# A change to a kernel

A Trainium2 kernel in Tile for eight cores. Each change is traced through the code before it is run; then its result is given, and at the end why.

## The inputs

From the reference program:

~~~python
kernel_name = 'mk_seq_preln_d1_jaxref_r4_71f852'
_drawn_inputs = setup_float32
def setup_float32(seed: int=0):
    np.random.seed(seed)
    _w = jnp.asarray
    def _L0_attn_setup():
        import jax, jax.numpy as jnp
        import numpy as np
        D_MODEL = 256
        N_HEADS = 16
        D_K = D_MODEL // N_HEADS
        SEQ = 1024
        BATCH = 2
        LOCAL_WINDOW = 128
        SCALE = 1.0 / float(np.sqrt(D_K))
        INIT = 1.0 / float(np.sqrt(D_MODEL))
        def _local_mask(seq_len: int) -> jnp.ndarray:
            i = jnp.arange(seq_len)[:, None]
            j = jnp.arange(seq_len)[None, :]
            return (j <= i) & (j >= i - LOCAL_WINDOW)
        key = jax.random.key(0)
        ks = jax.random.split(key, 9)
        mk = lambda k: jax.random.normal(k, (D_MODEL, D_MODEL), dtype=jnp.float32) * INIT
        return {'x': jax.random.normal(ks[0], (BATCH, SEQ, D_MODEL), dtype=jnp.float32), 'Wq': mk(ks[1]), 'bq': jnp.zeros((D_MODEL,), jnp.float32), 'Wk': mk(ks[2]), 'bk': jnp.zeros((D_MODEL,), jnp.float32), 'Wv': mk(ks[3]), 'bv': jnp.zeros((D_MODEL,), jnp.float32), 'Wo': mk(ks[4]), 'bo': jnp.zeros((D_MODEL,), jnp.float32)}
    _L0_attn_in = _L0_attn_setup()
    def _L0_ffn_setup():
        import jax, jax.numpy as jnp
        import numpy as np
        key = jax.random.key(0)
        kx, kw = jax.random.split(key)
        x = jax.random.normal(kx, (32, 1024, 256), dtype=jnp.float32)
        weight = jax.random.normal(kw, (256, 256), dtype=jnp.float32) * 0.01
        return {'x': x, 'weight': weight}
    _L0_ffn_in = _L0_ffn_setup()
    _d = {'L0_attn_x': _L0_attn_in['x'], 'L0_attn_Wq': _L0_attn_in['Wq'], 'L0_attn_bq': _L0_attn_in['bq'], 'L0_attn_Wk': _L0_attn_in['Wk'], 'L0_attn_bk': _L0_attn_in['bk'], 'L0_attn_Wv': _L0_attn_in['Wv'], 'L0_attn_bv': _L0_attn_in['bv'], 'L0_attn_Wo': _L0_attn_in['Wo'], 'L0_attn_bo': _L0_attn_in['bo'], 'L0_ffn_weight': _L0_ffn_in['weight']}
    _x0 = _d['L0_attn_x']
    _d['L0_attn_x'] = jax.random.normal(jax.random.fold_in(jax.random.key(0), 1), (8, 1024, 256), dtype=_x0.dtype)
    del _x0
    return _d
def setup_float32(seed=0):
    import zlib
    import numpy as np
    out = dict(_drawn_inputs(seed))
    spreads = {'L0_attn_bq': (0.0, 0.539),
     'L0_attn_bk': (0.0, 0.8),
     'L0_attn_bv': (0.0, 0.1),
     'L0_attn_bo': (0.0, 0.1)}
    factors = {}
    for name, (base, spread) in spreads.items():
        noise = np.random.default_rng([zlib.crc32(name.encode()), seed]).standard_normal(out[name].shape)
        drawn = base * np.exp(spread * noise) if base else spread * noise
        out[name] = jnp.asarray(drawn.astype(out[name].dtype))
    for name, factor in factors.items():
        out[name] = (out[name] * factor).astype(out[name].dtype)
    return out
def setup_inputs():
    return {k: jnp.asarray(v).astype(jnp.bfloat16) for k, v in setup_float32(0).items()}
~~~

## The kernel

This version passes the check below.

~~~python
import contextlib
from concourse import mybir, bass
import concourse.tile as tile
from concourse.libnrt import (
    TRN2_NUM_CORES_PER_NODE,
    PhysicalAddress,
    get_dma_mask_from_physical,
    logical_to_physical_core_id,
)
from concourse.kernels.custom_comms.operand import DstId, remote_transfer
F32 = mybir.dt.float32
BF16 = mybir.dt.bfloat16
ALU = mybir.AluOpType
ACTF = mybir.ActivationFunctionType
AX = mybir.AxisListType
PS = bass.MemoryType.PSUM
S = 1024
D = 256
H = 16
NT = 8
EPS_LN = 1e-5
EPS_ATT = 1e-9
SCALE = 0.25
CHUNKS = [(0, 2), (2, 2), (4, 1), (5, 1), (6, 1), (7, 1)]
LAG = 3
R_MIN = 1e-25
R_MAX = 1e25
NWARM = 12
NHOT = 0
SWITCH = 2
HOT = {0: 1, 1: 1, 2: 3, 3: 3, 4: 3}
def input_shard_spec():
    return {"L0_attn_x": (("core_a", "core_b", "hbm"), None, None)}
def kernel(tc, ins, outs):
    nc = tc.nc
    x = ins["L0_attn_x"]
    out = outs[0]
    pid = nc.sync.partition_id()
    with (
        tc.sbuf_pool(name="const", bufs=1) as cp,
        tc.sbuf_pool(name="work", bufs=2) as wp,
        tc.tile_pool(name="ps_s", bufs=2, space=PS) as ps_s,
        tc.tile_pool(name="ps_c", bufs=2, space=PS) as ps_c,
        tc.tile_pool(name="ps_m", bufs=2, space=PS) as ps_m,
    ):
        x_sb = cp.tile([128, NT, D], BF16, name="x_sb")
        xr = x[0].rearrange("(t p) d -> p t d", p=128)
        wsrc = {"q": "L0_attn_Wq", "k": "L0_attn_Wk", "v": "L0_attn_Wv", "o": "L0_attn_Wo", "f": "L0_ffn_weight"}
        w_sb = {n: cp.tile([128, 2, D], BF16, name=f"w{n}_sb") for n in wsrc}
        def loadw(eng, n):
            eng.dma_start(out=w_sb[n][:], in_=ins[wsrc[n]].rearrange("(c p) i -> p c i", p=128))
        junk = cp.tile([128, 256], BF16, name="junk")
        nc.vector.memset(junk[:], 0.0)
        brows = {n: cp.tile([128, D], BF16, name=f"b{n}row") for n in "qkv"}
        for n in "kqv":
            nc.vector.memset(brows[n][:], 0.0)
        bo = cp.tile([2, D], BF16, name="bo")
        def loadb(n):
            nc.sync.dma_start(out=brows[n][0:1], in_=ins[f"L0_attn_b{n}"].rearrange("(o d) -> o d", o=1))
        nc.sync.dma_start(out=x_sb[:, 0:2], in_=xr[:, 0:2])
        loadw(nc.scalar, "q")
        loadw(nc.scalar, "k")
        nc.sync.dma_start(out=x_sb[:, 2:4], in_=xr[:, 2:4])
        loadb("q")
        loadb("k")
        loadw(nc.sync, "v")
        nc.sync.dma_start(out=x_sb[:, 4:8], in_=xr[:, 4:8])
        loadw(nc.sync, "o")
        loadb("v")
        nc.sync.dma_start(out=bo[:], in_=ins["L0_attn_bo"].rearrange("(o d) -> o d", o=1).broadcast_to([2, D]))
        loadw(nc.sync, "f")
        prs = [cp.tile([128, 2, 2, 256], BF16, name=f"pr{i}") for i in range(6)]
        prl = [cp.tile([128, 2, 2, 2, 128], BF16, name=f"prl{i}") for i in range(2)]
        nc.scalar.preload_act_table_set("natural_log_exp_and_others")
        eps_c = cp.tile([128, 1], F32, name="eps_c")
        nc.vector.memset(eps_c[:], EPS_LN)
        ident = cp.tile([128, 128], BF16, name="ident")
        nc.gpsimd.memset(ident[:], 1.0)
        nc.gpsimd.affine_select(out=ident[:], in_=ident[:], pattern=[[-1, 128]], compare_op=ALU.is_equal,
                                fill=0.0, base=0, channel_multiplier=1)
        hm = cp.tile([128, 2], F32, name="hm")
        nc.vector.memset(hm[:, 0:1], 0.0)
        for r in range(4):
            nc.vector.memset(hm[32 * r:32 * r + 16, 0:1], 1.0)
        nc.vector.tensor_scalar(out=hm[:, 1:2], in0=hm[:, 0:1], scalar1=-1.0, scalar2=1.0, op0=ALU.mult, op1=ALU.add)
        ones_r = cp.tile([128, 256], BF16, name="ones_r")
        nc.vector.memset(ones_r[:], 1.0)
        nsel = cp.tile([2, 1], F32, name="nsel")
        nc.vector.memset(nsel[:], -1.0)
        nc.vector.memset(nsel[0:1, :], 0.0)
        ones_c = cp.tile([128, 1], BF16, name="ones_c")
        nc.vector.memset(ones_c[:], 1.0)
        xn = cp.tile([128, NT, D], BF16, name="xn")
        xnT = cp.tile([128, 2, S], BF16, name="xnT")
        st = cp.tile([128, NT, 6], F32, name="st1")
        mv = cp.tile([128, NT, 2], F32, name="mv1")
        rs = cp.tile([128, NT], F32, name="rs1")
        def ln_stats(src, t0, n, st, mv):
            for t in range(t0, t0 + n):
                nc.vector.bn_stats(out=st[:, t], in_=src(t))
                nc.vector.bn_aggr(out=mv[:, t], in_=st[:, t])
        def ln_rstd(t0, n, mv, rs):
            lg = wp.tile([128, n], F32, name="lg", tag=f"lg{n}")
            nc.scalar.activation(out=lg[:], in_=mv[:, t0:t0 + n, 1], func=ACTF.Ln, bias=eps_c[:], scale=1.0)
            nc.scalar.activation(out=rs[:, t0:t0 + n], in_=lg[:], func=ACTF.Exp, scale=-0.5)
        def ln_norm(src, dst, t, mv, rs):
            nc.vector.tensor_scalar(out=dst(t), in0=src(t), scalar1=mv[:, t, 0:1], scalar2=rs[:, t:t + 1],
                                    op0=ALU.subtract, op1=ALU.mult)
        xs_ = lambda t: x_sb[:, t]
        xn_ = lambda t: xn[:, t]
        wT = {}
        w_src = dict(w_sb)
        def make_wT(n, eng=None):
            t = cp.tile([128, 2, D], BF16, name=f"w{n}T")
            p = ps_m.tile([128, 2, D], BF16, name="pmb", tag="pm")
            for ic in range(2):
                for oc in range(2):
                    nc.tensor.transpose(p[:, ic, oc * 128:(oc + 1) * 128],
                                        w_src[n][:, oc, ic * 128:(ic + 1) * 128], ident[:])
            if eng is None:
                nc.scalar.copy(out=t[:], in_=p[:])
            else:
                eng.tensor_copy(t[:], p[:])
            wT[n] = t
        qT = cp.tile([128, 2, S], BF16, name="qT")
        kraw = cp.tile([128, 4, 2, 256], BF16, name="kraw")
        kTz = cp.tile([128, 2, 16, 2, 64], BF16, name="kTz")
        vbd = cp.tile([128, 16, 8, 34], BF16, name="vbd")
        bcolb = cp.tile([128, 2], BF16, name="bcolb")
        def ph_stats(p):
            ln_stats(xs_, 2 * p, 2, st, mv)
        def ph_rstd(p):
            ln_rstd(2 * p, 2, mv, rs)
        def ph_norm(p):
            for t in (2 * p, 2 * p + 1):
                ln_norm(xs_, xn_, t, mv, rs)
        def ph_T(p):
            ps = ps_m.tile([128, 2, D], BF16, name="pmb", tag="pm")
            for t in (2 * p, 2 * p + 1):
                for ic in range(2):
                    nc.tensor.transpose(ps[:, ic, (t - 2 * p) * 128:(t - 2 * p + 1) * 128],
                                        xn[:, t, ic * 128:(ic + 1) * 128], ident[:])
            nc.scalar.copy(out=xnT[:, :, p * 256:(p + 1) * 256], in_=ps[:])
        def proj(n, p):
            ps = ps_m.tile([128, 2, 256], F32, name="pm", tag="pm")
            for oc in range(2):
                for ic in range(2):
                    nc.tensor.matmul(ps[:, oc], wT[n][:, ic, oc * 128:(oc + 1) * 128],
                                     xnT[:, ic, p * 256:(p + 1) * 256], start=ic == 0, stop=False)
                nc.tensor.matmul(ps[:, oc], brows[n][:, oc * 128:(oc + 1) * 128], ones_r[:],
                                 start=False, stop=True)
            return ps
        def ph_q(p):
            nc.scalar.copy(out=qT[:, :, p * 256:(p + 1) * 256], in_=proj("q", p)[:])
        def ph_k(p):
            nc.scalar.copy(out=kraw[:, p], in_=proj("k", p)[:])
        def ph_kmask(p):
            for s in range(2):
                nc.vector.tensor_scalar(out=kTz[:, :, 4 * p:4 * p + 4, s, :],
                                        in0=kraw[:, p].rearrange("p o (k c) -> p o k c", c=64),
                                        scalar1=hm[:, s:s + 1], scalar2=None, op0=ALU.mult)
        def ph_v(p):
            ps = ps_m.tile([128, 4, 128], F32, name="pm", tag="pm")
            for kk in range(4):
                kap = 4 * p + kk
                for ic in range(2):
                    for s in range(2):
                        rhs = wT["v"][:, ic].rearrange("p (a s d) -> p a s d", s=2, d=16)[:, :, s, :]
                        nc.tensor.matmul(ps[64 * s:64 * s + 64, kk].rearrange("p (a d) -> p a d", d=16),
                                         xnT[:, ic, kap * 64:kap * 64 + 64], rhs, start=ic == 0, stop=ic == 1,
                                         skip_group_check=True)
            pv_ = ps[:].rearrange("p k (a d) -> p k a d", d=16)
            for s in range(2):
                dst = vbd[64 * s:64 * s + 64, 4 * p:4 * p + 4, :, 17 * s:17 * s + 16]
                if p >= 2:
                    nc.scalar.copy(out=dst, in_=pv_[64 * s:64 * s + 64])
                else:
                    nc.vector.tensor_copy(dst, pv_[64 * s:64 * s + 64])
        stack = contextlib.ExitStack()
        stack.enter_context(tc.manual_schedule(engines={mybir.EngineType.PE, mybir.EngineType.DVE,
                                                        mybir.EngineType.Activation, mybir.EngineType.Pool}))
        hot = ps_s.tile([128, 2, 512], F32, name="sc", tag="sc")
        for i in range(NWARM):
            nc.tensor.matmul(hot[:, i % 2, 0:256], junk[:, 0:128], junk[:], start=True, stop=True)
        tri = cp.tile([128, 2, 128], BF16, name="tri")
        msk = cp.tile([128, 2, 64], BF16, name="msk")
        ph_stats(0)
        ph_rstd(0)
        make_wT("q")
        make_wT("k")
        def fill(n):
            for i in range(n):
                nc.tensor.matmul(hot[:, i % 2, 0:256], junk[:, 0:128], junk[:], start=True, stop=True)
        nc.gpsimd.memset(tri[:], 1.0)
        nc.gpsimd.affine_select(out=tri[:, 0], in_=tri[:, 0], pattern=[[1, 128]], compare_op=ALU.is_ge,
                                fill=0.0, base=0, channel_multiplier=-1)
        nc.gpsimd.affine_select(out=tri[:, 1], in_=tri[:, 1], pattern=[[-1, 128]], compare_op=ALU.is_ge,
                                fill=0.0, base=0, channel_multiplier=1)
        for i, pr in enumerate(prs):
            z = 192 if i % 2 == 0 else 0
            nc.gpsimd.memset(pr[:, :, :, z:z + 64], 0.0)
        def vbd_blank(p):
            ks = slice(4 * p, 4 * p + 4)
            nc.gpsimd.memset(vbd[:, ks], 0.0)
            nc.gpsimd.memset(vbd[0:64, ks, :, 16:17], 1.0)
            nc.gpsimd.memset(vbd[64:128, ks, :, 33:34], 1.0)
        vbd_blank(0)
        vbd_blank(1)
        fill(4)
        ph_norm(0)
        ph_stats(1)
        ph_T(0)
        ph_rstd(1)
        fill(5)
        ph_k(0)
        ph_norm(1)
        ph_q(0)
        ph_kmask(0)
        ph_T(1)
        fill(3)
        for s in range(2):
            nc.vector.tensor_copy(msk[64 * s:64 * s + 64], tri[64 * s:64 * s + 64, :, 64 * s:64 * s + 64])
        pcs = {}
        started = set()
        rden = cp.tile([128, NT, H], F32, name="rden")
        def get_pc(j):
            if j not in pcs:
                pcs[j] = ps_c.tile([128, 512], F32, name="pc", tag="pc")
            return pcs[j]
        NG = 4 * (NT - 1) + 2
        def group(g):
            return (g // 4, g % 4 // 2, g % 2) if g < 4 * (NT - 1) else (NT - 1, g - 4 * (NT - 1), None)
        def scores(g, sc):
            t, rp, b = group(g)
            if b is not None:
                us = [(o, 2 * t + b, 192 * o, 192) for o in range(2)]
            else:
                us = [(o, 2 * t, 128 * o, 128) for o in range(2)] + [(o, 2 * t + 1, 256 + 64 * o, 64) for o in range(2)]
            for (o, kap, off, w) in us:
                for i in range(2):
                    r = 2 * rp + i
                    nc.tensor.matmul(sc[:, i, off:off + w],
                                     kTz[32 * r:32 * r + 32, o, kap].rearrange("p s c -> p (s c)"),
                                     qT[32 * r:32 * r + 32, o, 64 * kap:64 * kap + w], start=True, stop=True)
        def mask(eng, ap, which, n):
            eng.tensor_tensor(out=ap, in0=ap, in1=msk[:, which].unsqueeze(1).broadcast_to([128, n, 64]), op=ALU.mult)
        def exp(g, sc):
            t, rp, b = group(g)
            if b is not None:
                z = 64 * b
                nc.scalar.activation(out=prs[g % len(prs)][:, :, :, z:z + 192],
                                     in_=sc[:, :, 0:384].rearrange("p i (o c) -> p i o c", o=2),
                                     func=ACTF.Exp, scale=SCALE)
            else:
                nc.scalar.activation(out=prl[rp][:, :, 0], in_=sc[:, :, 0:256].rearrange("p i (o c) -> p i o c", o=2),
                                     func=ACTF.Exp, scale=SCALE)
                nc.scalar.activation(out=prl[rp][:, :, 1, :, 64:128],
                                     in_=sc[:, :, 256:384].rearrange("p i (o c) -> p i o c", o=2),
                                     func=ACTF.Exp, scale=SCALE)
        def mask_strips(g):
            t, rp, b = group(g)
            if b is not None:
                z = 64 * b
                v4 = prs[g % len(prs)][:].rearrange("p i o c -> p (i o) c")
                mask(nc.vector, v4[:, :, z:z + 64], 0, 4)
                mask(nc.gpsimd, v4[:, :, z + 128:z + 192], 1, 4)
            else:
                for kp in range(2):
                    a = prl[rp][:, :, kp, :, 64 * kp:64 * kp + 64]
                    nc.vector.tensor_tensor(out=a, in0=a, in1=msk[:, 0].unsqueeze(1).unsqueeze(1)
                                            .broadcast_to([128, 2, 2, 64]), op=ALU.mult)
        def pv(g, d):
            t, rp, b = group(g)
            def mm(j, lhsT, kap, p):
                nc.tensor.matmul(get_pc(j)[:, 34 * p:34 * p + 34], lhsT, vbd[:, kap, p],
                                 start=j not in started, stop=True, skip_group_check=True)
                started.add(j)
            if b is not None:
                for i in range(2):
                    for o in range(2):
                        mm(t + d, prs[g % len(prs)][:, i, o, 128 * d:128 * d + 128], 2 * t + b, 4 * o + 2 * rp + i)
            elif d == 0:
                for kp in range(2):
                    for i in range(2):
                        for o in range(2):
                            mm(t, prl[rp][:, i, kp, o], 2 * t + kp, 4 * o + 2 * rp + i)
        def keep_warm(j):
            nc.tensor.matmul(get_pc(j)[:, 272:512], junk[:, 0:128], junk[:, 0:240], start=j not in started, stop=True,
                             skip_group_check=True)
        y = cp.tile([128, NT, D], BF16, name="y")
        zn = cp.tile([128, NT, D], BF16, name="zn")
        st2 = cp.tile([128, NT, 6], F32, name="st2")
        mv2 = cp.tile([128, NT, 2], F32, name="mv2")
        rs2 = cp.tile([128, NT], F32, name="rs2")
        obs = [cp.tile([128, n, D], BF16, name=f"ob{c}") for c, (j0, n) in enumerate(CHUNKS)]
        evs = [cp.tile([128, 8, n, D], BF16, name=f"every{c}") for c, (j0, n) in enumerate(CHUNKS)]
        chunk_of = {j0 + i: (c, i) for c, (j0, n) in enumerate(CHUNKS) for i in range(n)}
        cns = {}
        okt = cp.tile([128, 2, NT * H], BF16, name="okt")
        okc = cp.tile([1, 1], F32, name="okc")
        bad = cp.tile([1, 1], F32, name="bad")
        allbad = cp.tile([1, 8, 1], F32, name="allbad")
        redo_f = cp.tile([1, 1], F32, name="redo_f")
        redo_i = cp.tile([1, 1], mybir.dt.int32, name="redo_i")
        madd = cp.tile([128, 4, 64], F32, name="madd")
        def check_range(j):
            hs = slice(j * H, j * H + H)
            nc.gpsimd.tensor_scalar(out=okt[:, 0, hs], in0=rden[:, j], scalar1=R_MIN, scalar2=None, op0=ALU.is_ge)
            nc.gpsimd.tensor_scalar(out=okt[:, 1, hs], in0=rden[:, j], scalar1=R_MAX, scalar2=None, op0=ALU.is_le)
            nc.gpsimd.tensor_tensor(out=okt[:, 0, hs], in0=okt[:, 0, hs], in1=okt[:, 1, hs], op=ALU.mult)
        def count_bad():
            p = ps_m.tile([128, 512], F32, name="pm", tag="pm")
            nc.tensor.matmul(p[0:1, 0:NT * H], ones_c[:], okt[:, 0], start=True, stop=True)
            nc.vector.tensor_reduce(out=okc[:], in_=p[0:1, 0:NT * H], axis=AX.X, op=ALU.add)
            nc.vector.tensor_scalar(out=bad[:], in0=okc[:], scalar1=-1.0, scalar2=float(128 * NT * H),
                                    op0=ALU.mult, op1=ALU.add)
        def attention_with_max():
            nc.gpsimd.memset(madd[:], 0.0)
            mf = madd[:].rearrange("p k c -> p (k c)")
            nc.gpsimd.affine_select(out=mf, in_=mf, pattern=[[1, 256]], compare_op=ALU.is_ge, fill=-1e30,
                                    base=0, channel_multiplier=-1)
            nc.gpsimd.affine_select(out=mf, in_=mf, pattern=[[-1, 256]], compare_op=ALU.is_ge, fill=-1e30,
                                    base=128, channel_multiplier=1)
            for j in range(NT):
                k0 = 0 if j else 2
                nk = 4 - k0
                kap = 2 * (j - 1) + k0
                pc = ps_c.tile([128, 512], F32, name="pc", tag="pc")
                pcs[j] = pc
                for p in range(8):
                    o, r = p // 4, p % 4
                    sc = ps_s.tile([128, 2, 512], F32, name="sc", tag="sc")
                    nc.tensor.matmul(sc[:, 0, 0:nk * 128], qT[32 * r:32 * r + 32, o, 128 * j:128 * j + 128],
                                     kTz[32 * r:32 * r + 32, o, kap:kap + nk].rearrange("p k s c -> p (k s c)"),
                                     start=True, stop=True)
                    sm = wp.tile([128, 4, 2, 64], F32, name="sm", tag="sm")
                    mx = wp.tile([128, 2], F32, name="mx", tag="mx")
                    scv = sc[:, 0, 0:nk * 128].rearrange("p (k s c) -> p k s c", s=2, c=64)
                    for s in range(2):
                        nc.vector.scalar_tensor_tensor(out=sm[:, 0:nk, s], in0=scv[:, :, s], scalar=SCALE,
                                                       in1=madd[:, k0:4], op0=ALU.mult, op1=ALU.add)
                        nc.vector.tensor_reduce(out=mx[:, s:s + 1], in_=sm[:, 0:nk, s], axis=AX.XY, op=ALU.max)
                    nm = wp.tile([128, 2], F32, name="nm", tag="nm")
                    nc.vector.tensor_scalar(out=nm[:], in0=mx[:], scalar1=-1.0, scalar2=None, op0=ALU.mult)
                    pq = wp.tile([128, 4, 2, 64], BF16, name="pq", tag="pq")
                    for s in range(2):
                        nc.scalar.activation(out=pq[:, 0:nk, s], in_=sm[:, 0:nk, s], func=ACTF.Exp,
                                             bias=nm[:, s:s + 1], scale=1.0)
                    pt = ps_m.tile([128, 4, 128], BF16, name="pmb", tag="pm")
                    for k in range(nk):
                        nc.tensor.transpose(pt[:, k], pq[:, k].rearrange("p s c -> p (s c)"), ident[:])
                    pts = wp.tile([128, 4, 128], BF16, name="pts", tag="pts")
                    nc.vector.tensor_copy(pts[:, 0:nk], pt[:, 0:nk])
                    for k in range(nk):
                        nc.tensor.matmul(pc[:, 34 * p:34 * p + 34], pts[:, k], vbd[:, kap + k, p],
                                         start=p == 0 and k == 0, stop=True, skip_group_check=True)
                for f in (tail_a1, tail_a2, tail_b, tail_b2, tail_c1, tail_c2, tail_d):
                    f(j)
        brow2 = cp.tile([128, D], BF16, name="brow2")
        nc.vector.memset(brow2[:], 0.0)
        def tail_a1(j):
            pc = pcs[j][:, 0:272].rearrange("p (h e) -> p h e", e=17)
            nc.vector.reciprocal(out=rden[:, j], in_=pc[:, :, 16])
            cn = wp.tile([128, H, 16], BF16, name="cn", tag="cn")
            nc.vector.tensor_tensor(out=cn[:], in0=pc[:, :, 0:16],
                                    in1=rden[:, j].unsqueeze(2).broadcast_to([128, H, 16]), op=ALU.mult)
            cns[j] = cn
        def tail_psum(j, dt):
            if j < NT - 2:
                return ps_m.tile([128, 256], dt, name="pmb" if dt == BF16 else "pm", tag="pm")[:]
            return ps_s.tile([128, 2, 512 if dt == F32 else 1024], dt, name="sc", tag="sc")[:, 0, 0:256]
        def tail_copy(j, dst, src, last):
            if j < last:
                nc.vector.tensor_copy(dst, src)
            else:
                nc.scalar.copy(out=dst, in_=src)
        def tail_T(j, src, name):
            p = tail_psum(j, BF16)
            for ic in range(2):
                nc.tensor.transpose(p[:, ic * 128:(ic + 1) * 128], src[:, ic * 128:(ic + 1) * 128], ident[:])
            d = wp.tile([128, 2, 128], BF16, name=name, tag=name, bufs=4)
            tail_copy(j, d[:].rearrange("p i c -> p (i c)"), p, NT - 2 if name == "cT" else NT - 3)
            cns[j] = d
        def tail_a2(j):
            tail_T(j, cns[j][:].rearrange("p h d -> p (h d)"), "cT")
        def tail_b(j):
            cT = cns[j]
            p = tail_psum(j, F32)
            nc.tensor.matmul(p, ones_r[:, 0:128], brow2[:], start=True, stop=False)
            nc.tensor.matmul(p, ident[:], x_sb[:, j], start=False, stop=False)
            for ic in range(2):
                nc.tensor.matmul(p, cT[:, ic], wT["o"][:, ic], start=False, stop=ic == 1)
            ln_stats(lambda t: p, j, 1, st2, mv2)
            cns[j] = p
        def tail_b2(j):
            ln_rstd(j, 1, mv2, rs2)
            nc.scalar.copy(out=y[:, j], in_=cns[j])
        def tail_c1(j):
            ln_norm(lambda t: y[:, t], lambda t: zn[:, t], j, mv2, rs2)
        def tail_c2(j):
            tail_T(j, zn[:, j], "zT")
        def tail_d(j):
            zT = cns.pop(j)
            p = tail_psum(j, F32)
            nc.tensor.matmul(p, ident[:], y[:, j], start=True, stop=False)
            for ic in range(2):
                nc.tensor.matmul(p, zT[:, ic], wT["f"][:, ic], start=False, stop=ic == 1)
            c, i = chunk_of[j]
            tail_copy(j, obs[c][:, i], p, NT - 3)
        def signs():
            a = cp.tile([128, 2, D], BF16, name="wf_s")
            b = cp.tile([128, 2, D], BF16, name="wf_n")
            nc.vector.tensor_scalar(out=a[:], in0=w_sb["f"][:], scalar1=0.0, scalar2=None, op0=ALU.is_gt)
            nc.vector.tensor_scalar(out=b[:], in0=w_sb["f"][:], scalar1=0.0, scalar2=None, op0=ALU.is_lt)
            nc.vector.tensor_tensor(out=a[:], in0=a[:], in1=b[:], op=ALU.subtract)
            w_src["f"] = a
        sx = cp.tile([128, 2], BF16, name="sx")
        sv = cp.tile([128, 2], BF16, name="sv")
        svf = cp.tile([128, 2], F32, name="svf")
        brow = cp.tile([2, D], F32, name="brow")
        brow_h = cp.tile([2, D], BF16, name="brow_h")
        def bias_1():
            p = ps_m.tile([128, 512], F32, name="pm", tag="pm")
            for ic in range(2):
                for t in range(NT):
                    nc.tensor.matmul(p[:, ic:ic + 1], xn[:, t, ic * 128:(ic + 1) * 128], ones_c[:],
                                     start=t == 0, stop=t == NT - 1)
            nc.vector.tensor_copy(sx[:], p[:, 0:2])
        def bias_2():
            p = ps_m.tile([128, 512], F32, name="pm", tag="pm")
            for oc in range(2):
                for ic in range(2):
                    nc.tensor.matmul(p[:, oc:oc + 1], wT["v"][:, ic, oc * 128:(oc + 1) * 128], sx[:, ic:ic + 1],
                                     start=ic == 0, stop=ic == 1)
                nc.tensor.matmul(p[:, 2 + oc:3 + oc], brows["v"][:, oc * 128:(oc + 1) * 128], ones_r[:, 0:1],
                                 start=True, stop=True)
            nc.vector.tensor_copy(bcolb[:], p[:, 2:4])
            nc.vector.scalar_tensor_tensor(out=svf[:], in0=bcolb[:], scalar=float(S), in1=p[:, 0:2],
                                           op0=ALU.mult, op1=ALU.add)
            nc.vector.tensor_scalar(out=sv[:], in0=svf[:], scalar1=EPS_ATT, scalar2=None, op0=ALU.mult)
        def bias_3():
            p = ps_m.tile([128, 512], F32, name="pm", tag="pm")
            for i, (col, c) in enumerate([(bcolb, 0), (bcolb, 1), (sv, 0), (sv, 1)]):
                nc.tensor.matmul(p[0:2, 0:D], col[:, c:c + 1].broadcast_to([128, 2]), wT["o"][:, c, :],
                                 start=i == 0, stop=i == 3)
            nc.vector.tensor_tensor(out=brow[:], in0=p[0:2, 0:D], in1=bo[:], op=ALU.add)
            nc.vector.tensor_copy(brow_h[:], brow[:])
            nc.vector.scalar_tensor_tensor(out=brow2[0:2], in0=brow_h[:], scalar=nsel[:], in1=brow[:],
                                           op0=ALU.mult, op1=ALU.add)
        extra = {i: [] for i in range(80)}
        def prl_blank():
            for pr in prl:
                nc.gpsimd.memset(pr[:, :, 1, :, 0:64], 0.0)
        for slot, fs in {
            0: [lambda: make_wT("v", nc.vector), lambda: ph_k(1), lambda: ph_stats(2)],
            1: [lambda: ph_v(0), lambda: ph_q(1), lambda: ph_kmask(1), lambda: ph_stats(3)],
            2: [lambda: ph_rstd(2)],
            3: [lambda: ph_rstd(3)],
            4: [lambda: ph_norm(2)],
            5: [lambda: ph_norm(3), lambda: vbd_blank(2)],
            6: [lambda: ph_T(2), lambda: ph_v(1)],
            8: [lambda: ph_k(2)],
            9: [lambda: ph_kmask(2), lambda: ph_q(2), lambda: vbd_blank(3)],
            10: [lambda: ph_T(3), lambda: make_wT("o")],
            11: [bias_1],
            12: [lambda: ph_k(3), signs],
            13: [lambda: ph_kmask(3), lambda: ph_q(3), prl_blank],
            14: [bias_2],
            15: [lambda: ph_v(2)],
            16: [bias_3],
            17: [lambda: make_wT("f")],
            20: [lambda: ph_v(3)],
        }.items():
            extra[slot] += fs
        def exchange(tcc, c, sem):
            j0, n = CHUNKS[c]
            for arm in tc.SwitchCoreId([mybir.EngineType.Pool], n=2 * TRN2_NUM_CORES_PER_NODE):
                rank = arm.logical % 8
                base = arm.logical - rank
                phys = [logical_to_physical_core_id(base + r, arm.node_id_4 & 1, trn_type="TRN2") for r in range(8)]
                if rank:
                    pa = PhysicalAddress.from_phys(phys[0])
                    tcc.remote_dma_fused([remote_transfer(
                        dst_ids=[DstId(rid=pa.rid, pnc=pa.pnc)],
                        dma_engine_mask=get_dma_mask_from_physical(phys[rank], phys[0]),
                        remote_sem=sem.sem, src=obs[c][:], dst=evs[c][:, rank])])
                else:
                    total = sum(bin(get_dma_mask_from_physical(phys[r], phys[0])).count("1") for r in range(1, 8))
                    tcc.wait_inc(sem, total, acquire=[evs[c][:]])
            with tc.If(pid == 0):
                nc.sync.dma_start(out=out[0].rearrange("(t p) d -> p t d", p=128)[:, j0:j0 + n], in_=obs[c][:])
                for i in range(n):
                    nc.sync.dma_start(out=out.rearrange("r (t p) d -> p r t d", p=128)[:, 1:8, j0 + i],
                                      in_=evs[c][:, 1:8, i])
        with tc.collective(replica_groups=[list(range(8))], shared_outs=[e[:] for e in evs] + [allbad[:]], sems=len(CHUNKS) + 1) as tcc:
            def send(c):
                if c == 0:
                    tcc.wait_entry_barrier(synchronizes=[evs[0][:]])
                exchange(tcc, c, tcc.sems[c])
            inc = []
            def tell_bad(j):
                if j == NT - 1:
                    count_bad()
                    inc.append(tcc.remote_dma_broadcast_einops(allbad[:], bad[:], remote_sem=tcc.sems[len(CHUNKS)],
                                                               repeat="R p f -> S p R f"))
            tails = {}
            for j in range(NT):
                a1 = (4 * j + 3 if j < NT - 1 else NG - 1) + LAG + 1
                b = max(a1 + 4, 18 + j)
                for f, slot in ((tail_a1, a1), (tail_a2, a1 + 2), (check_range, a1 + 1 if j == NT - 1 else a1 + 3), (tell_bad, a1 + 1), (tail_b, b), (tail_b2, b + 1),
                                (tail_c1, b + 2), (tail_c2, b + 4), (tail_d, b + 6)):
                    tails.setdefault(slot, []).append((f, j))
                c, i = chunk_of[j]
                if i == CHUNKS[c][1] - 1:
                    tails[slot].append((lambda j: send(chunk_of[j][0]), j))
            for g in range(max(tails) + 1):
                if g == SWITCH:
                    stack.close()
                if g < NG:
                    sc = ps_s.tile([128, 2, 512], F32, name="sc", tag="sc")
                    scores(g, sc)
                    for i in range(HOT.get(g, NHOT)):
                        keep_warm(max(started | {0}))
                ts = tails.get(g, [])
                for f, j in ts:
                    if f is tail_b2:
                        f(j)
                if g < NG:
                    exp(g, sc)
                if 0 <= g - LAG < NG:
                    pv(g - LAG, 0)
                if 0 <= g - LAG - 1 < NG:
                    pv(g - LAG - 1, 1)
                for f, j in ts:
                    if f in (tail_a1, tail_c1):
                        f(j)
                if 0 <= g - 2 < NG:
                    mask_strips(g - 2)
                for f, j in ts:
                    if f not in (tail_a1, tail_b2, tail_c1):
                        f(j)
                for f in extra[g]:
                    f()
            tcc.wait_inc(tcc.sems[len(CHUNKS)], inc[0], acquire=[allbad[:]])
            nc.vector.tensor_reduce(out=redo_f[:], in_=allbad[:].rearrange("p r f -> p (r f)"), axis=AX.X, op=ALU.max)
            nc.vector.tensor_copy(redo_i[:], redo_f[:])
        redo = nc.values_load(redo_i[:], min_val=0, max_val=128 * NT * H)
        with tc.If(redo > 0):
            attention_with_max()
            with tc.collective(replica_groups=[list(range(8))], shared_outs=[e[:] for e in evs],
                               sems=len(CHUNKS)) as again:
                again.wait_entry_barrier(synchronizes=[evs[0][:]])
                for c in range(len(CHUNKS)):
                    exchange(again, c, again.sems[c])
~~~

## The check

Each version is built for the chip and then run in the instruction-level simulator with its race detector on. The run must end, and the outputs must be finite and agree with the reference within bounds. A version can fail by a data race, a semaphore race, a deadlock, NaN or inf, wrong values, a read of memory that it has not written, or a refusal by the build. The simulator fills memory that was never written with NaN and refuses most reads of bytes that still belong to an earlier tile. Tile gives a tile its slot at its first write; tiles of one tag take their slots in the order in which the code first writes them, while other ready work may be reordered; a deadlock over slots is found when the kernel is built.

## Change 1, to the kernel above

~~~diff
--- before.py
+++ after.py
@@ -99,7 +99,11 @@
             for t in range(t0, t0 + n):
                 nc.vector.bn_stats(out=st[:, t], in_=src(t))
                 nc.vector.bn_aggr(out=mv[:, t], in_=st[:, t])
-        def ln_rstd(t0, n, mv, rs):
+        def ln_rstd(t0, n, mv, rs, pool):
+            if pool:
+                nc.gpsimd.tensor_scalar(out=rs[:, t0:t0 + n], in0=mv[:, t0:t0 + n, 1], scalar1=EPS_LN, scalar2=-0.5,
+                                        op0=ALU.add, op1=ALU.pow)
+                return
             lg = wp.tile([128, n], F32, name="lg", tag=f"lg{n}")
             nc.scalar.activation(out=lg[:], in_=mv[:, t0:t0 + n, 1], func=ACTF.Ln, bias=eps_c[:], scale=1.0)
             nc.scalar.activation(out=rs[:, t0:t0 + n], in_=lg[:], func=ACTF.Exp, scale=-0.5)
@@ -130,7 +134,7 @@
         def ph_stats(p):
             ln_stats(xs_, 2 * p, 2, st, mv)
         def ph_rstd(p):
-            ln_rstd(2 * p, 2, mv, rs)
+            ln_rstd(2 * p, 2, mv, rs, p >= 2)
         def ph_norm(p):
             for t in (2 * p, 2 * p + 1):
                 ln_norm(xs_, xn_, t, mv, rs)
@@ -393,7 +397,7 @@
             ln_stats(lambda t: p, j, 1, st2, mv2)
             cns[j] = p
         def tail_b2(j):
-            ln_rstd(j, 1, mv2, rs2)
+            ln_rstd(j, 1, mv2, rs2, j < 4)
             nc.scalar.copy(out=y[:, j], in_=cns[j])
         def tail_c1(j):
             ln_norm(lambda t: y[:, t], lambda t: zn[:, t], j, mv2, rs2)
~~~

### Trace

1. The diff, hunk by hunk.
 - Hunk 1: `ln_rstd` gains a parameter `pool`. When it is true, one `nc.gpsimd.tensor_scalar` reads `mv[:, t0:t0 + n, 1]` (F32, SBUF), adds `EPS_LN`, raises to -0.5 and writes `rs[:, t0:t0 + n]`; no `lg` tile is made.
 - Hunk 2: `ph_rstd(p)` passes `p >= 2`, touching `mv1` and `rs1` columns 4 to 7.
 - Hunk 3: `tail_b2(j)` passes `j < 4`, touching `mv2` and `rs2` columns 0 to 3.
 - No PSUM bank, semaphore or shape changes. Tags `lg2` and `lg1` lose some users.

2. Callers. `ln_rstd` is called in `ph_rstd` and `tail_b2` only, and both now pass five arguments: `ln_rstd(2 * p, 2, mv, rs, p >= 2)` and `ln_rstd(j, 1, mv2, rs2, j < 4)`. No call is left with four.

3. Operand legality. `st1`, `mv1`, `rs1`, `mv2` and `rs2` come from `cp`, an SBUF pool, so the rule in the Trainium skill's PSUM page that GpSimd cannot touch PSUM is not met. The input for n=2 is [128, 2] with a step of 2 floats; the output is [128, 2] with step 1. For n=1 both are [128, 1]. Both are F32, at 4-byte multiples. Immediates are floats.

4. Is `pow` available on Pool's `tensor_scalar`? The printed kernel uses Pool `tensor_scalar` with `is_ge` and `is_le`, and `tensor_tensor` with `mult`. The two-op form appears on VectorE only. The Trainium skill does not say which ALU ops GpSimd takes, nor mentions `pow`. Nothing printed refuses it; this stays an unsettled risk of a build refusal.

5. Value. The old path gives exp(-0.5·ln(var + 1e-5)). The new one gives (var + 1e-5)^(-0.5), with `op0` add first and `op1` pow second, in the operand order in0 op scalar. The base is at least about 1e-5 since variance is non-negative, so no NaN comes from a negative base. For x near unit variance the result is near 1. The same number is obtained apart from rounding.

6. Writers before readers, `ph_rstd(2)`. Slot 0 runs `ph_stats(2)`, which writes `mv` 4 and 5; slot 2 runs `ph_rstd(2)` on Pool; slot 4 runs `ph_norm(2)` on DVE reading `rs` 4 and 5. For p=3: slots 1, 3 and 5. Tile tracks RAW through the tiles, so DVE to Pool to DVE waits are generated.

7. Queue order as a deadlock question. `manual_schedule` includes Pool and is closed at `g == SWITCH`, which is 2, before slot 2's `extra`. Slots 2 and 3 are thus traced after the close, so Tile may place them. `ph_norm(2)` in slot 4 follows its Pool producer in code. Pool work ahead of it, `mask(nc.gpsimd, ...)` for group 0 in slot 2, depends on `exp(0)` from slot 0; no backward dependence on `ph_norm(2)` exists. No cycle.

8. Tails. For j=0: a1 = 3+3+1 = 7, b = max(11, 18) = 18, so `tail_b` is in slot 18, `tail_b2` in 19, `tail_c1` in 20. For j=3: a1 = 19, b = 23, `tail_b2` 24, `tail_c1` 25. For j=4: b = 27, `lg` path. In slot 24, `tail_b2` comes before `exp`; its Pool op reads `mv2[:, 3]` written in slot 23. Inside the Pool queue, `exchange` for chunk 0 is sent at j=1: b = 19, `tail_d` slot 25. Could the Pool wait for `total` on core 0 stand ahead of an op that others need? The other ranks send after their own slot 25, without needing core 0's later Pool work. Core 0's Pool ops for j=0..3, at slots 19 to 24, are coded before that send; a delay of later masks is not a cycle.

9. Slot tags. `lg1` now starts at j=4; `lg2` serves p=0 and 1 only. Each reader immediately follows its writer, so two buffers suffice. In `attention_with_max`, `tail_b2` for j<4 uses Pool too, with every input written in that loop by `tail_b`.

10. Pool to Pool hazard. The GPSIMD page of the Trainium skill warns that a Pool instruction reading partitions another core wrote needs a wait. The new instruction reads and writes the same partitions, and its neighbours touch other tiles, so that hazard is absent.

11. Table set: `y` copy and `exp` remain on ScalarE, unaffected.

12. Forecast. The riskiest new access is DVE's read of `rs` after Pool's write, closed by Tile's dependency on the `rs1` and `rs2` tiles. The remaining uncertainty is the builder's acceptance of `pow` on Pool. A pass is expected.

Verdict before the run: it passes the check (chance of passing: 83 in 100).

### Result

The version was refused by the build.

~~~text
AssertionError: tensor_scalar on nc.gpsimd: op0=add and op1=pow must each be one of bypass, add, subtract, mult, max, min, is_equal, is_gt, is_ge, is_le, is_lt, the Pool engine's TENSOR_SCALAR op set (neuron-cc: NCC_IXCG966 "Instruction engine check failed (Pool)"; a bit-vector op pair is a Vector-engine-only form there, NCC_IBIR766). not_equal and the bit-vector ops run on nc.vector.tensor_scalar; divide, pow, mod and abs_max on neither engine's tensor_scalar
~~~

## Trying a fix

The build refuses the new `nc.gpsimd.tensor_scalar` in `ln_rstd`: its `op0=ALU.add` is in the Pool set that the message lists, its `op1=ALU.pow` is not. Step 4 left this open as a risk. The message also says that `pow` runs on neither engine's `tensor_scalar`, so VectorE is no way out. `ph_rstd` for p of 2 and 3 and `tail_b2` for j below 4 share this one line. This repair supplies (var + `EPS_LN`)^(-0.5) on Pool from listed ops, since a return to Ln and Exp would undo the change. Newton's step y = y·(1.5 - 0.5·v·y·y) needs only `mult` and `add`. The seed max(1.5 - 0.5·v, 0.25) has a y·y·v below 3 for v below 48, where the step converges.

~~~diff
--- before.py
+++ after.py
@@ -102,6 +102,15 @@
         def ln_rstd(t0, n, mv, rs, pool):
             if pool:
-                nc.gpsimd.tensor_scalar(out=rs[:, t0:t0 + n], in0=mv[:, t0:t0 + n, 1], scalar1=EPS_LN, scalar2=-0.5,
-                                        op0=ALU.add, op1=ALU.pow)
+                r = rs[:, t0:t0 + n]
+                nh = wp.tile([128, n], F32, name="nh", tag=f"nh{n}")
+                nq = wp.tile([128, n], F32, name="nq", tag=f"nq{n}")
+                nc.gpsimd.tensor_scalar(out=nh[:], in0=mv[:, t0:t0 + n, 1], scalar1=-0.5, scalar2=-0.5 * EPS_LN,
+                                        op0=ALU.mult, op1=ALU.add)
+                nc.gpsimd.tensor_scalar(out=r, in0=nh[:], scalar1=1.5, scalar2=0.25, op0=ALU.add, op1=ALU.max)
+                for _ in range(6):
+                    nc.gpsimd.tensor_tensor(out=nq[:], in0=r, in1=r, op=ALU.mult)
+                    nc.gpsimd.tensor_tensor(out=nq[:], in0=nq[:], in1=nh[:], op=ALU.mult)
+                    nc.gpsimd.tensor_scalar(out=nq[:], in0=nq[:], scalar1=1.5, scalar2=None, op0=ALU.add)
+                    nc.gpsimd.tensor_tensor(out=r, in0=r, in1=nq[:], op=ALU.mult)
                 return
             lg = wp.tile([128, n], F32, name="lg", tag=f"lg{n}")
~~~

Every Pool op is now in the message's list or printed in `check_range`. Normal inputs give first variances near 1, and the second ones likely stay between 0.5 and 4. At 2.5, near the worst seed, y·sqrt(v) goes 0.40, 0.56, 0.75, 0.92, 0.99 and then almost 1, within six steps. The new risks are accuracy outside about 0.02 to 45 and a longer Pool queue; the four small tags take little SBUF. A pass is likely. Chance of passing: 88 in 100.

The patched version passed the check.

The run confirms that Pool's `tensor_scalar` takes the remaining ops and that six steps meet the bounds; the patched version was not run on a chip. The patch cures the fault and keeps the work on Pool. It gives up range: "outside about 0.02 to 45" is too wide, since at 45 six steps leave the result about 13% low, while 40 comes out right.

## Why change 1 failed

The rule that decides the case is the message's own: both ops of a Pool `tensor_scalar` must belong to its printed set. Before the change no Pool `tensor_scalar` had a second op, and those in `check_range` used only comparisons from that set. The message names no call. Likely it is the first traced with `pool` true, `ph_rstd(2)` in slot 2, since `ph_rstd(0)` and `ph_rstd(1)` pass false and `tail_b2(0)` falls in slot 19.

On a chip. The build refuses this version, so no program exists and nothing reaches a chip.

The trace in hindsight. Step 4 reached the deciding place and left it open: "Nothing printed refuses it; this stays an unsettled risk of a build refusal." Step 12 then forecast a pass. What the printed code showed before the run was that `op1=ALU.pow` had no precedent on Pool, and that no Pool `tensor_scalar` took two ops. The set itself stands only in the message, so a refusal could be feared from the code but not derived from it. The patched version has two-op Pool forms that pass, `mult` with `add` and `add` with `max`, so the op was at fault and not the two-op form.

Step 8 treats the Pool wait for `total` as standing in the queue, yet by default `wait_inc` executes nothing and holds no engine; later uses of `evs[c]` wait. Its finding of no cycle is unaffected.

To carry over. When an elementwise op moves to `nc.gpsimd.tensor_scalar`, check both `op0` and `op1` against the Pool set that the message prints; `pow` is not in it, although the power -0.5 can be built on Pool from `mult`, `add` and `max` by Newton steps, over the range of inputs in which the seed converges within the steps given.
